# A change to a kernel

A Trainium2 kernel in raw Bass. Each change is traced through the code before it is run; then its result is given, and at the end why.

## The inputs

From the reference program:

~~~python
kernel_name = 'mk_recurrent_d1_jaxref_r8_89405d'
_drawn_inputs = setup_inputs
def setup_inputs(seed: int=0):
    np.random.seed(seed)
    _w = jnp.asarray
    def _L0_attn_setup():
        import jax, jax.numpy as jnp
        import numpy as np
        D = 128
        H = 16
        DH = D // H
        key = jax.random.key(seed)
        ks = jax.random.split(key, 7)
        s = 0.02
        return {'z': jax.random.normal(ks[0], (8, 128, D), dtype=jnp.float32), 'ln_w': jnp.ones((D,), dtype=jnp.float32), 'ln_b': jnp.zeros((D,), dtype=jnp.float32), 'W_qkv': jax.random.normal(ks[1], (D, 3 * D), dtype=jnp.float32) * s, 'b_qkv': jnp.zeros((3 * D,), dtype=jnp.float32), 'W_proj': jax.random.normal(ks[2], (D, D), dtype=jnp.float32) * s, 'b_proj': jnp.zeros((D,), dtype=jnp.float32)}
    _L0_attn_in = _L0_attn_setup()
    def _L0_ffn_setup():
        import jax, jax.numpy as jnp
        import numpy as np
        from jax import lax
        D = 128
        H = 512
        E = 8
        TOPK = 2
        key = jax.random.key(seed)
        ks = jax.random.split(key, 7)
        s = 0.02
        return {'x': jax.random.normal(ks[0], (2, 256, D), dtype=jnp.float32), 'W1': jax.random.normal(ks[1], (E, D, H), dtype=jnp.float32) * s, 'b1': jnp.zeros((E, H), dtype=jnp.float32), 'W2': jax.random.normal(ks[2], (E, H, D), dtype=jnp.float32) * s, 'b2': jnp.zeros((E, D), dtype=jnp.float32), 'Wr': jax.random.normal(ks[3], (D, E), dtype=jnp.float32) * s, 'br': jnp.zeros((E,), dtype=jnp.float32)}
    _L0_ffn_in = _L0_ffn_setup()
    _d = {'L0_attn_z': _L0_attn_in['z'], 'L0_attn_ln_w': _L0_attn_in['ln_w'], 'L0_attn_ln_b': _L0_attn_in['ln_b'], 'L0_attn_W_qkv': _L0_attn_in['W_qkv'], 'L0_attn_b_qkv': _L0_attn_in['b_qkv'], 'L0_attn_W_proj': _L0_attn_in['W_proj'], 'L0_attn_b_proj': _L0_attn_in['b_proj'], 'L0_ffn_W1': _L0_ffn_in['W1'], 'L0_ffn_b1': _L0_ffn_in['b1'], 'L0_ffn_W2': _L0_ffn_in['W2'], 'L0_ffn_b2': _L0_ffn_in['b2'], 'L0_ffn_Wr': _L0_ffn_in['Wr'], 'L0_ffn_br': _L0_ffn_in['br']}
    _x0 = _d['L0_attn_z']
    _d['L0_attn_z'] = jax.random.normal(jax.random.fold_in(jax.random.key(seed), 1), (4, 1024, 128), dtype=_x0.dtype)
    del _x0
    return _d
def setup_inputs(seed=0):
    import zlib
    import numpy as np
    out = dict(_drawn_inputs(seed))
    spreads = {'L0_attn_ln_w': (1.0, 0.6),
     'L0_attn_ln_b': (0.0, 0.8),
     'L0_attn_b_qkv': (0.0, 0.8),
     'L0_attn_b_proj': (0.0, 0.8),
     'L0_ffn_b1': (0.0, 0.8),
     'L0_ffn_b2': (0.0, 0.1),
     'L0_ffn_br': (0.0, 0.1)}
    factors = {'L0_attn_W_qkv': 8.0, 'L0_attn_W_proj': 8.0, 'L0_ffn_W1': 2.961, 'L0_ffn_W2': 2.671}
    for name, (base, spread) in spreads.items():
        noise = np.random.default_rng([zlib.crc32(name.encode()), seed]).standard_normal(out[name].shape)
        drawn = base * np.exp(spread * noise) if base else spread * noise
        out[name] = jnp.asarray(drawn.astype(out[name].dtype))
    for name, factor in factors.items():
        out[name] = (out[name] * factor).astype(out[name].dtype)
    return out
~~~

## The kernel

This version passes the check below. Parts that the changes do not touch are left out, as marked.

~~~python
from contextlib import ExitStack
import concourse.bass as bass
from concourse import mybir
ALU = mybir.AluOpType
ACT = mybir.ActivationFunctionType
AX = mybir.AxisListType
F32 = mybir.dt.float32
F32R = mybir.dt.float32r
BF16 = mybir.dt.bfloat16
I32 = mybir.dt.int32
P = 128
TG = 512
TT = TG // P
# ... lines 14 to 22 left out
class Chain:
    def __init__(self, eng, sem):
        self.eng, self.sem, self.n = eng, sem, 0
    def mark(self, ins):
        self.n += 1
        ins.then_inc(self.sem, 1)
# ... lines 29 to 39 left out
def attention_and_experts(nc, x, ln_w, ln_b, w_qkv, b_qkv, w_proj, b_proj, w1, b1, w2, b2, w_r, b_r, out):
    B, N, D = x.shape
    E, _, HID = w1.shape
    H = 16
    DH = D // H
    SCALE = float(DH) ** -0.5
    NG = B * N // TG
    HC = HID // P
    HT = E * HC
    KT = N // P
# ... lines 50 to 53 left out
    PAIRS = B * H // 2
    PB = H // 2
    QROWS = DH * SLOTS
    SROWS = QROWS + PARTS
    VR = DH + 1
# ... lines 59 to 66 left out
    assert D == P and N % TG == 0 and N // TG == 2 and HID % P == 0 and SROWS <= HALF
    x_g = x.rearrange("b (g t p) d -> (b g) p t d", p=P, t=TT)
    out_g = out.rearrange("b (g t p) d -> (b g) p t d", p=P, t=TT)
    q_dram = nc.dram_tensor("q_rows_dram", (B, D, SLOTS, N), BF16, kind="Internal").ap()
    k_dram = nc.dram_tensor("k_rows_dram", (B, D, SLOTS, N), BF16, kind="Internal").ap()
    w_dram = nc.dram_tensor("expert_w_dram", (NG, TT, E, P), F32, kind="Internal").ap()
    r_dram = nc.dram_tensor("rden_dram", (PAIRS, 2 * 2, TG), F32, kind="Internal").ap()
    m_dram = nc.dram_tensor("neg_max_dram", (PAIRS, NM, P), BF16, kind="Internal").ap()
    with ExitStack() as ctx:
# ... lines 76 to 79 left out
        xh = sb("xn_t_hi", [P, NG, TG], F32R)
        xl = sb("xn_t_lo", [P, NG, TG], F32R)
        ffn = sb("ffn_t", [P, NG, TG])
        v_sb = sb("v_sb", [P, B * KT, H, VR])
# ... lines 84 to 89 left out
        cols = sb("cols", [P, 64])
# ... lines 91 to 95 left out
        fs = lambda name, shape, dt=F32: sb(name, shape, dt, ffn_ctx)
        w1h = fs("w1_hi", [P, E, HID], F32R)
        w1l = fs("w1_lo", [P, E, HID], F32R)
        w2h = fs("w2_hi", [P, E, SC * D], F32R)
        w2l = fs("w2_lo", [P, E, SC * D], F32R)
        w2f = fs("w2_full", [P, E, D])
        wbc = fs("expert_w_bc", [P, WBR, TG])
        hh = fs("h_hi", [P, HR, TG], F32R)
        hl = fs("h_lo", [P, HR, TG], F32R)
        h32 = fs("h_split", [P, FR, TG])
        hf = fs("h_full", [P, 2, TG])
        prod = fs("prod", [P, 2, TG])
        acc = fs("acc", [P, TG])
        xz = fs("xz", [P, TT, D])
        xnT = fs("xn_t", [P, TG])
# ... lines 111 to 118 stand in the diff
        mv = fs("mean_var", [P, TT, 2])
        nwt = fs("newton", [P, 7, TT])
        guess = fs("guess", [P, TT], I32)
        lg = fs("logits", [P, TT, E])
        top = fs("top8", [P, TT, 8])
        rt = fs("router", [P, 6, TT, E])
        rs = fs("router_sum", [P, 2, TT])
        wT = xnT[0:TT * E, 0:P]
        gt = qkf[:, 0, :]
        rows = acc[0:48, 0:P]
        ffn_ctx.close()
        w_raw = ffn
        v_raw = v_sb[:, KT:, :, :].rearrange("p t h r -> p (t h r)")
        att_ctx = ExitStack()
        ats = lambda name, shape, dt=F32: sb(name, shape, dt, att_ctx)
        p_sb = ats("p_ring", [P, PR, 2, 2, TG])
        wp_sb = ats("wp_sb", [P, D])
        o_sb = ats("o_sb", [P, 2, TG])
        heads = ats("heads_t", [P, NG, TG])
        rden_t = ats("rden_t", [P, 2, 2, TG])
        den = ats("den", [P, 2, 2 * 2 * TG // P])
        rden = ats("rden", [P, 2, 2 * 2 * TG // P])
        wp_last = ats("wp_last", [2 * DH, D])
        rden_last = ats("rden_last", [P, 2, 2, TT])
        msa = ats("msa", [P, 2, TT, 2 * DH])
        msaT = ats("msa_t", [2 * DH, 2, TG])
        y = ats("y", [P, NG, TG])
        x_out = ats("x_out", [P, NG, TT, D])
        att_ctx.close()
# ... lines 148 to 153 stand in the diff
        early_bank = [bank[6], bank[7]]
        MAXES = [(p, t, c) for p in range(PAIRS) for t in range(NT) for c in range(2)]
        EARLY_PAIRS = 10
        EARLY = EARLY_PAIRS * 4 * NT
        BLOCKS = PAIRS * KT
        MAX_FROM = 2
        MAX_BLOCKS = BLOCKS - 2 * KT
        RING = []
        ring_at = {}
        ALL_SINGLES = [m + (hh,) for m in MAXES for hh in (1, 0)]
        SINGLES = ALL_SINGLES[EARLY:]
# ... lines 165 to 206 left out
        C_LNW, C_LNB, C_BQ, C_BK, C_BP = (HT + E + i for i in range(5))
        NROW = HT + E + 5
        BESIDE = NG - NG // B
        def col(i):
            return cols[:, i:i + 1]
        sems = {}
        def S(name):
            if name not in sems:
                sems[name] = sem("s_" + name)
            return sems[name]
        s_wbc = [sem(f"s_wbc{e}") for e in range(E)]
        def wait(eng, name, it, per, k):
            if isinstance(it, int):
                if it * per + k > 0:
                    eng.wait_ge(S(name), it * per + k)
            else:
                eng.wait_ge(S(name), it * per + k)
        def raw_slot(n):
            return n if n < RAW + RAW_V else n - RAW - RAW_V
        def raw(n):
            k = raw_slot(n)
            return w_raw[:, k, :] if k < RAW else v_raw[:, (k - RAW) * TG:(k - RAW + 1) * TG]
        def weights_lo(eng, n):
# ... lines 230 to 232 left out
            w = HID if n % 2 == 0 else SC * D
            eng.tensor_tensor(lo[:, e, :], raw(n)[:, 0:w], hi[:, e, :].bitcast(F32), ALU.subtract)\
                .then_inc(S("w_lo"), 1)
        def G(t, g):
            return t[:, g, :] if isinstance(g, int) else t[:, bass.ds(g, 1), :].rearrange("p a t -> p (a t)")
# ... lines 238 to 273 left out
        def expert_phase(experts, pre, first=None, extra=None):
            full = range(HT)
            extra = extra or {}
            for g in range(NG):
                now = {k: steps for k, steps in experts(g).items() if g or k not in AHEAD.values()}
# ... lines 279 to 286 left out
        def sp_weight(sp, n):
# ... lines 288 to 290 left out
            dst = raw(n)
            if n % 2 == 0:
                sp.dma_start(dst, w1[e, :, :]).then_inc(S(f"w_raw{slot}"), 16)
            else:
                sp.dma_start(dst[:, 0:SC * D].rearrange("p (c d) -> p c d", c=SC),
                             w2[e, 0:SC * P, :].rearrange("(c p) d -> p c d", p=P)).then_inc(S(f"w_raw{slot}"), 16)
        def sp_load_x(sp, g):
            wait(sp, "t2", g, 1, 0)
            src = x_g[g] if isinstance(g, int) else x_g[bass.ds(g, 1)].rearrange("a p t d -> (a p) t d")
            sp.dma_start(xz[:, :, :], src).then_inc(S("x"), 16)
        def sp_store_w(sp, g):
            wait(sp, "wT", g, 1, 1)
            dst = w_dram[g] if isinstance(g, int) else w_dram[bass.ds(g, 1)].rearrange("a t e p -> (a t) e p")
            sp.dma_start(dst.rearrange("t e p -> (t e) p"), wT).then_inc(S("w_st"), 16)
        def sp_store_qk(sp, g):
            b, half = g // 2, g % 2
            tokens = slice(half * TG, (half + 1) * TG) if isinstance(g, int) else bass.ds(half * TG, TG)
            def batch(t):
                return t[b] if isinstance(g, int) else t[bass.ds(b, 1)].rearrange("a r i t -> (a r) i t")
            wait(sp, "qp", g, 2, 1)
            dst = batch(q_dram)[:, :, tokens]
            sp.dma_start(dst[:, 0:3, :], qkp[:, 0, :, :]).then_inc(S("qp_st"), 16)
            sp.dma_start(dst[:, 3:5, :], qkp[:, 0, 0:2, :]).then_inc(S("qp_st"), 16)
            sp.dma_start(dst[:, 5:6, :], qkp[:, 0, 0:1, :]).then_inc(S("qp_st"), 16)
            wait(sp, "qp", g, 2, 2)
            dst = batch(k_dram)[:, :, tokens]
            sp.dma_start(dst[:, 0:2, :], qkp[:, 1, 0:2, :]).then_inc(S("qp_st"), 16)
            sp.dma_start(dst[:, 2:4, :], qkp[:, 1, 0:2, :]).then_inc(S("qp_st"), 16)
            sp.dma_start(dst[:, 4:6, :], qkp[:, 1, 0:3:2, :]).then_inc(S("qp_st"), 16)
        def sp_wbc(sp, g, e):
# ... lines 321 to 323 left out
            src = w_dram[g, :, e, :] if isinstance(g, int) else \
                w_dram[bass.ds(g, 1), :, e, :].rearrange("a t p -> (a t) p")
            sp.dma_start(wbc[:, e % WBR, :].rearrange("p (t c) -> p t c", t=TT), src.partition_broadcast(P))\
                .then_inc(s_wbc[e], 16)
        def sp_rows(sp, p, q_to, k_to, name):
            b, slot = p // PB, p % 2
            for hh in range(2):
                h = 2 * (p % PB) + hh
                rows = slice(HALF * hh, HALF * hh + QROWS)
                for t, to in ((q_dram, q_to[rows, slot, :]),
                              (k_dram, k_to[rows, slot, hh, :] if k_to is k_m else k_to[rows, slot, :])):
                    rows_of = t[b].rearrange("(h d) s t -> h (d s) t", d=DH)[h]
# ... lines 336 to 346 left out
        def sp_heads(sp, p):
            b, slot = p // PB, p % 2
            sp.wait_ge(S("oe"), p + 1)
            for hh in range(2):
                h = 2 * (p % PB) + hh
                for a in range(2):
                    at = VC * (2 * hh + a)
                    sp.dma_start(heads[DH * h:DH * (h + 1), 2 * b + a, :], o_sb[at:at + DH, slot, :])\
                        .then_inc(S(f"o_st{slot}"), 16)
            n = TG // den.shape[2]
            for t in range(4):
                sp.dma_start(den[t * n:(t + 1) * n, slot, :],
                             o_sb[VC * t + DH:VC * t + VR, slot, :].rearrange("a (n k) -> a n k", n=n))\
# ... lines 360 to 365 left out
        def sp_rden_in(sp, p):
# ... lines 367 to 370 left out
            for hh in range(2):
                h = 2 * (p % PB) + hh
                for a in range(2):
                    sp.dma_start(rden_t[DH * h:DH * (h + 1), b % 2, a, :],
                                 r_dram[p, 2 * hh + a, :].partition_broadcast(DH)).then_inc(S(f"r_ld{b}"), 16)
# ... lines 376 to 379 left out
        def sp_score_rows(sp, p):
            if p > 1:
                sp.wait_ge(S("S"), 2 * KT * (p - 1))
            sp_rows(sp, p, q_s, k_s, "st")
        @block.sync
        def _(sp):
            sp_load_x(sp, 0)
            for r0, r1, src in ((0, HT, b1.rearrange("e (c p) -> (e c) p", p=P)), (HT, HT + E, b2),
                                (C_LNW, C_LNW + 1, ln_w.rearrange("(a p) -> a p", a=1)),
                                (C_LNB, C_LNB + 1, ln_b.rearrange("(a p) -> a p", a=1)),
                                (C_BQ, C_BQ + 2, b_qkv[0:2 * D].rearrange("(a p) -> a p", p=P)),
# ... lines 391 to 403 stand in the diff
            sp_load_x(sp, 1)
            def spread_w(g, es=range(E)):
                for e in es:
                    sp_wbc(sp, g, e)
            for n in range(RAW + RAW_V, 2 * E):
                sp_weight(sp, n)
            sp_store_w(sp, 0)
            spread_w(0, range(WBR))
            sp_store_qk(sp, 0)
            spread_w(0, range(WBR, E))
            for g in range(1, NG):
# ... lines 415 to 441 left out
            sp.dma_start(wp_last[:, :], w_proj[D - 2 * DH:D, :]).then_inc(S("wp"), 16)
# ... lines 443 to 471 left out
        def _(pool):
# ... lines 473 to 478 left out
            def pre(g):
                def rest(w):
                    def step():
                        wait(pool, ("qf", "kf")[w], g, 1, 1)
                        pool.tensor_tensor(qkf[:, w, :], qkf[:, w, :], qkp[:, w, 0, :], ALU.subtract)\
                            .then_inc(S("r1"), 1)
                    return step
                def third(w):
                    def step():
                        wait(pool, "p1", g, 2, w + 1)
# ... lines 489 to 496 stand in the diff
                if p > 1:
                    pool.wait_ge(S("mT"), p - 1)
                r = nm[:, slot, :, :]
                part = [nmp[:, slot, :, i, :] for i in range(PARTS)]
                ch.mark(pool.tensor_copy(part[0], r))
                ch.sync()
                ch.mark(pool.tensor_tensor(r, r, part[0], ALU.subtract))
                ch.sync()
                ch.mark(pool.tensor_copy(part[1], r))
                ch.end()
                pool.tensor_tensor(part[2], r, part[1], ALU.subtract).then_inc(S("nmp"), 1)
            def newton(g, k):
                def step():
                    if g == 0 and k == 1:
                        return
                    y, hv, a = (nwt[:, i, :] for i in (1 if k == 1 else 4, 2, 3))
                    wait(pool, "guess", g, 2, k)
                    for n in range(NEWTON):
                        ch.mark(pool.tensor_tensor(a, y, y, ALU.mult))
                        ch.sync()
                        ch.mark(pool.tensor_tensor(a, a, hv, ALU.mult))
                        ch.sync()
                        ch.mark(pool.tensor_scalar(a, a, 1.5, None, ALU.add))
                        if n < NEWTON - 1:
                            ch.sync()
                            ch.mark(pool.tensor_tensor(y, y, a, ALU.mult))
                            ch.sync()
                    if k == 1:
                        ch.sync()
                        ch.mark(pool.tensor_tensor(y, y, a, ALU.mult))
                        ch.end()
                        pool.tensor_tensor(nwt[:, 5, :], nwt[:, 6, :], y, ALU.mult).then_inc(S("nwt"), 1)
                    else:
                        ch.end()
                        pool.tensor_tensor(y, y, a, ALU.mult).then_inc(S("nwt"), 1)
                return step
            def experts(g):
                def add(e):
                    def step():
# ... lines 536 to 538 left out
                        pool.tensor_tensor(acc[:, :], acc[:, :], prod[:, e % 2, :], ALU.add).then_inc(S("acc"), 1)
# ... lines 540 to 550 left out
                plan = {4 * e + 8: [add(e)] for e in range(1, E - 1)}
# ... lines 552 to 560 left out
            def value_ones():
                pool.wait_ge(S("w_lo"), 2 * E)
                pool.memset(v_sb[:, :, :, DH:VR], 1.0).then_inc(S("v_ones"), 1)
            def normalise_heads(b):
                last = b == B - 1
                rows = slice(0, D - 2 * DH) if last else slice(0, D)
# ... lines 567 to 569 left out
                for a in range(2):
                    g = 2 * b + a
                    pool.tensor_tensor(heads[rows, g, :], heads[rows, g, :], rden_t[rows, b % 2, a, :], ALU.mult)\
# ... lines 573 to 582 left out
            for p in range(EARLY_PAIRS, PAIRS):
                g = p - EARLY_PAIRS
                if g < NG:
                    pool.tensor_tensor(y[:, g, :], xh[:, g, :].bitcast(F32), xl[:, g, :].bitcast(F32),
                                       ALU.add).then_inc(S("xf"), 1)
# ... lines 588 to 592 left out
        def _(act):
            act.wait_ge(S("cols_t"), 1)
            act.activation(cols[:, 0:NROW], b7[:, 0:NROW], ACT.Copy).then_inc(S("cols"), 1)
            def weights_hi(n):
                e, slot = n // 2, raw_slot(n)
                hi = (w1h, w2h)[n % 2]
                act.wait_ge(S(f"w_raw{slot}"), 16 if slot == n else 32)
                w = HID if n % 2 == 0 else SC * D
                act.activation(hi[:, e, :], raw(n)[:, 0:w], ACT.Copy).then_inc(S("w_hi"), 1)
            def pre(g):
                def normalise():
                    wait(act, "nwt", g, 2, 1)
                    for t in range(TT):
                        i = act.activation(xz[:, t, :], xz[:, t, :], ACT.Identity, scale=nwt[:, 1, t:t + 1],
                                           bias=nwt[:, 5, t:t + 1])
                    i.then_inc(S("xn"), 1)
# ... lines 609 to 615 stand in the diff
                def z_t():
# ... lines 617 to 623 stand in the diff
                    wait(act, "nwt", g, 2, 2)
                    wait(act, "t1", g, 1, 1)
                    for t in range(TT):
                        i = act.activation(xz[:, t, :], xz[:, t, :], ACT.Copy, scale=nwt[:, 4, t:t + 1])
                    i.then_inc(S("zn"), 1)
                def qk(w):
                    def step():
                        wait(act, ("q", "k")[w], g, 1, 1)
                        wait(act, "qp", g, 2, w - 1)
                        if w == 0 and g > 1:
                            act.wait_ge(S("gated"), g - 1)
                        bk, bias = ((b5, C_BQ), (b6, C_BK))[w]
                        act.activation(qkf[:, w, :], bk[:, :], ACT.Identity, bias=col(bias))
                        wait(act, "qp_st", g, QP_ST, 0)
                        act.activation(qkp[:, w, 0, :], bk[:, :], ACT.Identity, bias=col(bias))\
                            .then_inc(S(("qf", "kf")[w]), 1)
                    return step
                def tanh():
                    wait(act, "dlt", g, 1, 1)
                    act.activation(rt[:, 1, :, :], rt[:, 0, :, :], ACT.Tanh, scale=0.5).then_inc(S("th"), 1)
                def w_t():
# ... lines 645 to 651 stand in the diff
                        wait(act, "h", g, HT, i + 1)
                        up = bank[i % 2][:, :]
                        if not split(i):
                            wait(act, "m2", g, HT, i + 1 - 2 * HC)
                            act.activation(hf[:, (i // HC) % 2, :], up, ACT.Gelu, bias=col(C_B1 + i))\
                                .then_inc(S("hf"), 1)
                            return
                        j = nth(i)
                        before = chunk(j - HR) if j >= HR else chunk(j - HR + HS) - HT
                        wait(act, "m2", g, HT, before + 1)
                        act.activation(hh[:, (g * HS + j) % HR, :], up, ACT.Gelu, bias=col(C_B1 + i))\
                            .then_inc(S("hh"), 1)
                        hl_done(act, g, chunk(j - FR) if j >= FR else chunk(j - FR + HS) - HT)
                        act.activation(h32[:, (g * HS + j) % FR, :], up, ACT.Gelu, bias=col(C_B1 + i))\
                            .then_inc(S("h32"), 1)
                    return step
                def gate():
                    wait(act, "acc", g, E - 1, E - 1)
                    act.wait_ge(S("qp"), 2 * (g + 2))
                    act.activation(gt, ffn[:, g, :], ACT.Tanh, scale=0.5).then_inc(S("gate"), 1)
# ... lines 672 to 675 left out
            def neg_max_t(p, early=False):
                m_tr = (b5 if early else ring_bank(("mT", p)))[0:NM, 0:P // 2].bitcast(BF16)
# ... lines 678 to 680 left out
                act.activation(nmT[:, p % 2, :], m_tr, ACT.Copy).then_inc(S("mTc"), 1)
# ... lines 682 to 686 left out
            def o_copy(p):
# ... lines 688 to 691 left out
                act.activation(o_sb[:, p % 2, :], o_bank[:, :], ACT.Copy).then_inc(S("oe"), 1)
            for n in range(BLOCKS):
                p, kt = divmod(n, KT)
                for a in range(2):
# ... lines 696 to 699 left out
                    act.activation(p_sb[:, n % PR, a, :, :].rearrange("p h t -> p (h t)"), scores_bank[s % 2],
                                   ACT.Exp, scale=SCALE).then_inc(S("P"), 1)
# ... lines 702 to 708 left out
            act.activation(msaT[:, 0, :], bank[0][0:2 * DH, :], ACT.Copy).then_inc(S("tmc_a"), 1)
        @block.tensor
        def _(pe):
            pe.wait_ge(S("ident"), 2)
            pe.wait_ge(S("rows"), 6 * 16)
            pe.transpose(b7[:, 0:NROW], rows[0:NROW, :], ident[0:NROW, 0:NROW]).then_inc(S("cols_t"), 1)
            def pre(g):
                def t1():
                    wait(pe, "xn", g, 1, 1)
                    wait(pe, "wT", g, 1, 0)
                    turned = sum(t < (g - 1) * HT + 9 for t in EARLY_TURN)
                    if turned:
                        pe.wait_ge(S("mTc"), turned)
                    for t in range(TT):
                        m = pe.transpose(b5[:, t * P:(t + 1) * P], xz[:, t, :], ident[:, :])
# ... lines 724 to 741 stand in the diff
                    pe.matmul(b5[:, :], wqkv_sb[:, 0:D], znT[:, :], start=True, stop=True).then_inc(S("q"), 1)
                    pe.matmul(b6[:, :], wqkv_sb[:, D:2 * D], znT[:, :], start=True, stop=True).then_inc(S("k"), 1)
                def w_t():
                    wait(pe, "w", g, 1, 1)
# ... lines 746 to 758 stand in the diff
                        if i == 0:
                            wait(pe, "xl", g, 1, 1)
                        if isinstance(g, int) and g == 0 and i % HC == 0:
                            n = 2 * (i // HC) + 2
                            pe.wait_ge(S("w_lo"), n)
                        gelu_done(pe, g, i - 2)
                        e, c = i // HC, i % HC
                        o = bank[i % 2][:, :]
                        ws = slice(c * P, (c + 1) * P)
                        pe.matmul(o, w1h[:, e, ws], G(xh, g), start=True, stop=False)
# ... lines 769 to 771 left out
                def down(i):
                    def step():
# ... lines 774 to 777 left out
                        ws = slice(c * D, (c + 1) * D)
                        if not split(i):
                            wait(pe, "hf", g, E, e + 1)
                            if isinstance(g, int) and g == 0 and e == 0:
# ... lines 782 to 796 left out
            def early_scores(m):
# ... lines 798 to 802 left out
                pe.matmul(early_bank[m % 2][:, :], q_m[:, p % 2, t * P:(t + 1) * P],
                          k_m[:, p % 2, hh, c * TG:(c + 1) * TG], start=True, stop=True).then_inc(S("M"), 1)
            def max_scores(u):
# ... lines 806 to 808 left out
                if u == 0:
                    pe.wait_ge(S("R"), EARLY)
                    pe.wait_ge(S("mTc"), EARLY_PAIRS)
                    pe.wait_ge(S("vd"), NG)
                ring_free(pe, ("max", u))
                rows = slice(HALF * hh, HALF * hh + QROWS)
                pe.matmul(ring_bank(("max", u))[:, :], q_m[rows, p % 2, t * P:(t + 1) * P],
                          k_m[rows, p % 2, hh, c * TG:(c + 1) * TG], start=True, stop=True).then_inc(S("M"), 1)
            def m_t(p, early=False):
# ... lines 818 to 822 left out
                m_tr = (b5 if early else ring_bank(("mT", p)))[0:NM, 0:P // 2].bitcast(BF16)
# ... lines 824 to 832 left out
            def scores(s, singles):
# ... lines 834 to 841 left out
                for hh in range(2):
                    rows = slice(HALF * hh, HALF * hh + SROWS)
                    i = pe.matmul(scores_bank[s % 2][:, hh * TG:(hh + 1) * TG], k_s[rows, slot, kt * P:(kt + 1) * P],
                                  q_s[rows, slot, a * TG:(a + 1) * TG], start=True, stop=True)
# ... lines 846 to 848 left out
            def pv(n):
# ... lines 850 to 859 left out
                for hh in range(2):
                    for a in range(2):
                        at = VC * (2 * hh + a)
                        i = pe.matmul(o_bank[at:at + VR, :], v_sb[:, b * KT + kt, 2 * (p % PB) + hh, :],
# ... lines 864 to 866 left out
            def last_out():
                pe.wait_ge(S("oe"), PAIRS)
                for j in range(TT):
# ... lines 870 to 872 left out
            def last_turn(a):
                pe.wait_ge(S("od"), 1)
                pe.wait_ge(S("P"), 2 * BLOCKS)
                for j in range(TT):
                    m = pe.transpose(bank[a][0:2 * DH, j * P:(j + 1) * P], msa[:, a, j, :], ident[:, :])
                m.then_inc(S("tm"), 1)
            def project(g):
# ... lines 880 to 885 left out
                rows = slice(0, D) if g < BESIDE else slice(0, D - 2 * DH)
# ... lines 887 to 893 left out
            def y_turn(g):
# ... lines 895 to 897 left out
                for t in range(TT):
# ... lines 899 to 936 left out
        def _(dve):
            ch = Chain(dve, S("dve_own"))
            def guess_rsqrt(g, k):
                def step():
                    v, y, hv = (nwt[:, i, :] for i in (0, 1 if k == 1 else 4, 2))
                    if k == 1:
                        ch.mark(dve.tensor_scalar(v, mv[:, :, 1], EPS, None, ALU.add))
                        ch.mark(dve.tensor_scalar(nwt[:, 6, :], mv[:, :, 0], -1.0, None, ALU.mult))
                    else:
                        wait(dve, "nwt", g, 2, 1)
                        r = nwt[:, 1, :]
                        ch.mark(dve.tensor_tensor(v, mv[:, :, 1], r, ALU.mult))
                        ch.sync()
                        ch.mark(dve.tensor_tensor(v, v, r, ALU.mult))
                        ch.sync()
                        ch.mark(dve.tensor_scalar(v, v, EPS, None, ALU.add))
                    ch.sync()
                    ch.mark(dve.tensor_scalar(guess[:, :], v.bitcast(I32), 1, None, ALU.logical_shift_right))
                    ch.mark(dve.tensor_scalar(hv, v, -0.5, None, ALU.mult))
                    ch.sync()
                    dve.tensor_scalar(y.bitcast(I32), guess[:, :], -1.0, float(RSQRT_GUESS), ALU.mult, ALU.add)\
                        .then_inc(S("guess"), 1)
                    if g == 0 and k == 1:
                        newton()
                return step
            def newton():
                y, hv, a = (nwt[:, i, :] for i in (1, 2, 3))
                dve.wait_ge(S("guess"), 1)
                for n in range(NEWTON):
                    ch.mark(dve.tensor_tensor(a, y, y, ALU.mult))
                    ch.sync()
                    ch.mark(dve.tensor_tensor(a, a, hv, ALU.mult))
                    ch.sync()
                    ch.mark(dve.scalar_tensor_tensor(y, a, 1.5, y, ALU.add, ALU.mult))
                    ch.sync()
                dve.tensor_tensor(nwt[:, 5, :], nwt[:, 6, :], y, ALU.mult).then_inc(S("nwt"), 1)
            def spread(t0, t1):
                def step():
                    for t in range(t0, t1):
                        i = dve.bn_stats(st1[:, t, :], xz[:, t, :])
                    ch.mark(i)
                return step
            def moments():
                ch.sync()
                for t in range(TT):
                    i = dve.bn_aggr(mv[:, t, :], st1[:, t, :])
                ch.mark(i)
                ch.sync()
            def pre(g):
                def x_here():
                    wait(dve, "x", g, 16, 16)
                def low_x():
                    wait(dve, "xh", g, 1, 1)
# ... lines 990 to 997 stand in the diff
                        i = dve.max(top[:, t, :], lg[:, t, :])
                    ch.mark(i)
                    ch.sync()
                    dve.tensor_tensor(rt[:, 0, :, :], lg[:, :, :], top[:, :, 0:1].broadcast_to([P, TT, E]),
                                      ALU.subtract).then_inc(S("dlt"), 1)
                    ch.mark(dve.tensor_tensor(rt[:, 2, :, :], lg[:, :, :], top[:, :, 1:2].broadcast_to([P, TT, E]),
                                              ALU.is_ge))
                def router_weights():
                    wait(dve, "th", g, 1, 1)
                    ch.mark(dve.tensor_scalar(rt[:, 3, :, :], rt[:, 1, :, :], 1.0, None, ALU.add))
                    ch.mark(dve.tensor_scalar(rt[:, 4, :, :], rt[:, 1, :, :], -1.0, 1.0, ALU.mult, ALU.add))
                    ch.sync()
                    ch.mark(dve.reciprocal(rt[:, 4, :, :], rt[:, 4, :, :]))
                    ch.sync()
                    ch.mark(dve.tensor_tensor(rt[:, 3, :, :], rt[:, 3, :, :], rt[:, 4, :, :], ALU.mult))
                def router_sum():
                    ch.sync()
                    ch.mark(dve.tensor_tensor(rt[:, 3, :, :], rt[:, 3, :, :], rt[:, 2, :, :], ALU.mult))
                    ch.sync()
                    ch.mark(dve.tensor_reduce(rs[:, 0, :], rt[:, 3, :, :], AX.X, ALU.add))
                    ch.sync()
                    ch.mark(dve.reciprocal(rs[:, 1, :], rs[:, 0, :]))
                def router_done():
                    ch.end()
                    wait(dve, "wt", g, 1, 0)
                    dve.tensor_tensor(rt[:, 5, :, :], rt[:, 3, :, :],
                                      rs[:, 1, :].unsqueeze(2).broadcast_to([P, TT, E]), ALU.mult)\
                        .then_inc(S("w"), 1)
                def second(w):
                    def step():
# ... lines 1028 to 1046 stand in the diff
                        j = nth(i)
                        wait(dve, "h32", g, HS, j + 1)
                        before = chunk(j - HR) if j >= HR else chunk(j - HR + HS) - HT
                        wait(dve, "m2", g, HT, before + 1)
                        dve.tensor_tensor(hl[:, (g * HS + j) % HR, :], h32[:, (g * HS + j) % FR, :],
                                          hh[:, (g * HS + j) % HR, :].bitcast(F32), ALU.subtract)\
                            .then_inc(S("hl_v"), 1)
                    return step
                def combine(e):
                    def step():
                        wait(dve, "m2", g, HT, (e + 1) * HC)
                        if isinstance(g, int):
# ... lines 1059 to 1065 left out
                        dst = prod[:, e % 2, :] if e else acc[:, :]
                        dve.scalar_tensor_tensor(dst, bank[2 + e % 2][:, :], col(C_B2 + e), wbc[:, e % WBR, :],
                                                 ALU.add, ALU.mult).then_inc(S("stt"), 1)
                    return step
                def total():
                    wait(dve, "stt", g, E, E)
                    wait(dve, "acc", g, E - 1, E - 2)
                    dve.tensor_tensor(G(ffn, g), acc[:, :], prod[:, (E - 1) % 2, :], ALU.add).then_inc(S("acc"), 1)
                def gated():
                    wait(dve, "gate", g, 1, 1)
                    dve.scalar_tensor_tensor(ffn[:, g, :], gt, 1.0, ffn[:, g, :], ALU.add, ALU.mult)\
# ... lines 1077 to 1096 left out
                halves = [mx[:, p % MXR, c, :].rearrange("p (h t) -> p h t", h=2) for c in range(2)]
                dve.tensor_tensor(nm[:, p % 2, :, :], halves[0], halves[1], ALU.min).then_inc(S("mn"), 1)
            def early_max(m):
                def step():
                    p, t, c, hh = ALL_SINGLES[m]
                    if p >= MXR and (t, c, hh) == (0, 0, 1):
                        dve.wait_ge(S("mn"), p - MXR + 1)
                    dve.wait_ge(S("M"), m + 1)
                    dve.tensor_reduce(mx[:, p % MXR, c, hh * NT + t:hh * NT + t + 1], early_bank[m % 2], AX.X, ALU.max,
                                      negate=True).then_inc(S("R"), 1)
                return step
# ... lines 1108 to 1114 stand in the diff
                beside.setdefault(EARLY_AT[m], []).append(early_max(m))
            for p in range(EARLY_PAIRS):
                beside.setdefault(EARLY_MIN[p], []).append(lambda p=p: half_min(p))
            prepare_first(pre, experts, {12: lo(range(2)), 14: lo([2]), 17: lo([3]), 21: lo(range(4, RAW))}, AHEAD_V)
            expert_phase(experts, pre, first={2 * (n - RAW) + 6: lo([n]) for n in range(RAW, 2 * E)}, extra=beside)
            def head_rden(p):
                slot = p % 2
                dve.wait_ge(S(f"den{slot}"), 64 * (p // 2 + 1))
                if p > 1:
                    dve.wait_ge(S(f"r_st{slot}"), 16 * (p // 2))
                dve.reciprocal(rden[:, slot, :], den[:, slot, :]).then_inc(S("rd"), 1)
            def last_head_out():
                dve.wait_ge(S("ot"), 1)
                turned = o_bank[:, :].rearrange("p (j h a r) -> p h a j r", h=2, a=2, r=VC)
                dve.reciprocal(rden_last[:, :, :, :], turned[:, :, :, :, DH]).then_inc(S("rd"), 1)
                dve.wait_ge(S("rd"), PAIRS)
                for hh in range(2):
                    i = dve.tensor_tensor(msa[:, :, :, DH * hh:DH * (hh + 1)], turned[:, hh, :, :, 0:DH],
                                          rden_last[:, hh, :, :].unsqueeze(3).broadcast_to([P, 2, TT, DH]), ALU.mult)
                i.then_inc(S("od"), 1)
            def last_copy():
                dve.wait_ge(S("tm"), 2)
                dve.tensor_copy(msaT[:, 1, :], bank[1][0:2 * DH, :]).then_inc(S("tmc"), 1)
            def sum_y(g):
                wait(dve, "tp", 0, 0, g + 1)
                wait(dve, "xf", 0, 0, g + 1)
                dve.scalar_tensor_tensor(y[:, g, :], project_bank(g)[:, :], col(C_BP), y[:, g, :],
                                         ALU.add, ALU.add).then_inc(S("y"), 1)
            def gate_y(g):
# ... lines 1144 to 1148 left out
                dve.tensor_tensor(y[:, g, :], y[:, g, :], ffn[:, g, :], ALU.mult).then_inc(S("yg"), 1)
            def finish(g):
# ... lines 1151 to 1153 left out
                dst = x_out[:, g, :, :]
                dve.scalar_tensor_tensor(dst, y_bank(g)[:, :].rearrange("p (t d) -> p t d", d=D),
                                         0.5 if g < NG - 1 else 1.0, dst,
                                         ALU.mult, ALU.add).then_inc(S("ty"), 1)
# ... lines 1158 to 1161 left out
            dve.wait_ge(S("vd"), NG)
# ... lines 1163 to 1206 left out
~~~

## The check

Each version is built for the chip and then run in the instruction-level simulator with its race detector on. The run must end, and the outputs must be finite and agree with the reference within bounds. A version can fail by a data race, a semaphore race, a deadlock, NaN or inf, wrong values, a read of memory that it has not written, or a refusal by the build. The simulator fills memory that was never written with NaN and refuses most reads of bytes that still belong to an earlier tile.

## Change 1, to the kernel above

~~~diff
--- before.py
+++ after.py
@@ -111,8 +111,8 @@
         znT = fs("zn_t", [P, TG])
         qkf = fs("qk_full", [P, 2, TG])
         qkp = fs("qk_parts", [P, 2, PARTS, TG], BF16)
-        wqkv_sb = fs("wqkv_sb", [P, 3 * D])
-        wr_sb = fs("wr_sb", [P, E])
+        wqkv_sb = fs("wqkv_sb", [P, 3 * D + E])
+        wvr_sb = wqkv_sb[:, 2 * D:3 * D + E]
         bv_bc = fs("bv_bc", [P, D])
         br_bc = fs("br_bc", [P, E])
         st1 = fs("bn_parts", [P, TT, 6])
@@ -148,6 +148,8 @@
         psum = ctx.enter_context(nc.psum_tensor("psum", [P, 8 * TG], F32))
         bank = [psum[:, i * TG:(i + 1) * TG] for i in range(8)]
         b5, b6, b7 = bank[5], bank[4], bank[7]
+        lv_at = 5 * TG - (D + E)
+        lv = psum[:, lv_at:lv_at + TT * (D + E)].rearrange("p (t c) -> p t c", c=D + E)
         scores_bank = [psum[:, 2 * i * TG:(2 * i + 2) * TG] for i in range(2)]
         o_bank = bank[4]
         ring = [bank[5], bank[6], bank[7]]
@@ -391,13 +393,13 @@
                                 (C_BP, C_BP + 1, b_proj.rearrange("(a p) -> a p", a=1))):
                 sp.dma_start(rows[r0:r1, :], src).then_inc(S("rows"), 16)
             sp_weight(sp, 0)
-            sp.dma_start(wr_sb[:, :], w_r).then_inc(S("const"), 16)
+            sp.dma_start(wqkv_sb[:, 3 * D:3 * D + E], w_r).then_inc(S("wr"), 16)
             sp_weight(sp, 1)
-            sp.dma_start(wqkv_sb[:, :], w_qkv).then_inc(S("const"), 16)
-            sp.dma_start(br_bc[:, :], b_r.partition_broadcast(P)).then_inc(S("const"), 16)
+            sp.dma_start(wqkv_sb[:, 0:3 * D], w_qkv).then_inc(S("wqkv"), 16)
+            sp.dma_start(br_bc[:, :], b_r.partition_broadcast(P)).then_inc(S("br"), 16)
+            sp.dma_start(bv_bc[:, :], b_qkv[2 * D:3 * D].partition_broadcast(P)).then_inc(S("bv"), 16)
             for n in (2, 3):
                 sp_weight(sp, n)
-            sp.dma_start(bv_bc[:, :], b_qkv[2 * D:3 * D].partition_broadcast(P)).then_inc(S("const"), 16)
             sp.dma_start(w2f[:, :, :], w2.rearrange("e (c p) d -> p e c d", p=P)[:, :, SC, :]).then_inc(S("w2f"), 16)
             for n in range(4, RAW + RAW_V):
                 sp_weight(sp, n)
@@ -489,8 +491,8 @@
                         pool.tensor_tensor(qkp[:, w, 2, :], qkf[:, w, :], qkp[:, w, 1, :], ALU.subtract)\
                             .then_inc(S("qp"), 1)
                     return step
-                return {4: [newton(g, 1)], 10: [newton(g, 2)], 21: [rest(0)], 22: [rest(1)],
-                        25: [third(0)], 26: [third(1)]}
+                return {4: [newton(g, 1)], 10: [newton(g, 2)], 22: [rest(0)], 23: [rest(1)],
+                        26: [third(0)], 27: [third(1)]}
             def neg_parts(p):
                 slot = p % 2
                 pool.wait_ge(S("mn"), p + 1)
@@ -609,7 +611,7 @@
                 def x_t():
                     wait(act, "t1", g, 1, 1)
                     wait(act, "xl", g, 1, 0)
-                    wait(act, "lg", g, 1, 0)
+                    wait(act, "lv", g, 1, 0)
                     wait(act, "w_st", g, 16, 0)
                     act.activation(xnT[:, :], b5[:, :], ACT.Copy).then_inc(S("xnT"), 1)
                     act.activation(xh[:, g, :], b5[:, :], ACT.Copy).then_inc(S("xh"), 1)
@@ -617,7 +619,7 @@
                     if isinstance(g, int) and g == 0:
                         act.wait_ge(S("cols"), 1)
                     wait(act, "t2", g, 1, 1)
-                    wait(act, "v", g, 1, 0)
+                    wait(act, "k", g, 1, 0)
                     act.activation(znT[:, :], b6[:, :], ACT.Identity, scale=col(C_LNW), bias=col(C_LNB))\
                         .then_inc(S("znT"), 1)
                 def z_scale():
@@ -645,7 +647,12 @@
                     wait(act, "wt", g, 1, 1)
                     wait(act, "w_st", g, 16, 0)
                     act.activation(wT, b5[0:TT * E, 0:P], ACT.Copy).then_inc(S("wT"), 1)
-                return {7: [normalise], 10: [x_t], 13: [z_scale], 15: [z_t], 17: [tanh], 19: [qk(0)], 21: [qk(1)], 23: [w_t]}
+                def value_weights():
+                    act.wait_ge(S("lnb_v"), 1)
+                    act.activation(wvr_sb[:, 0:D], wvr_sb[:, 0:D], ACT.Copy, scale=col(C_LNW))\
+                        .then_inc(S("wv"), 1)
+                return {7: [normalise], 9: [value_weights] if g == 0 else [], 10: [x_t], 13: [z_scale], 17: [z_t, tanh],
+                        20: [qk(0)], 22: [qk(1)], 24: [w_t]}
             def experts(g):
                 def gelu(i):
                     def step():
@@ -724,18 +731,24 @@
                     m.then_inc(S("t1"), 1)
                 def t2():
                     wait(pe, "zn", g, 1, 1)
-                    wait(pe, "vd", g, 1, 0)
+                    wait(pe, "vd", g, 1, 1)
                     for t in range(TT):
                         m = pe.transpose(b6[:, t * P:(t + 1) * P], xz[:, t, :], ident[:, :])
                     m.then_inc(S("t2"), 1)
-                def logits():
+                def value_bias():
+                    pe.wait_ge(S("cols"), 1)
+                    pe.wait_ge(S("wqkv"), 16)
+                    pe.matmul(b7[:, 0:D], col(C_LNB).broadcast_to([P, P]), wqkv_sb[:, 2 * D:3 * D],
+                              start=True, stop=True).then_inc(S("lnb_v"), 1)
+                def logits_and_values():
                     wait(pe, "xh", g, 1, 1)
+                    wait(pe, "kf", g, 1, 0)
                     if g == 0:
-                        pe.wait_ge(S("const"), 4 * 16)
+                        pe.wait_ge(S("wr"), 16)
+                        pe.wait_ge(S("wv"), 1)
                     for t in range(TT):
-                        m = pe.matmul(b5[:, t * E:(t + 1) * E], xnT[:, t * P:(t + 1) * P], wr_sb[:, :],
-                                      start=True, stop=True)
-                    m.then_inc(S("lg"), 1)
+                        m = pe.matmul(lv[:, t, :], xnT[:, t * P:(t + 1) * P], wvr_sb, start=True, stop=True)
+                    m.then_inc(S("lv"), 1)
                 def qk():
                     wait(pe, "znT", g, 1, 1)
                     wait(pe, "dlt", g, 1, 1)
@@ -746,13 +759,7 @@
                     wait(pe, "qf", g, 1, 1)
                     pe.transpose(b5[0:TT * E, 0:P], rt[:, 5, :, :].rearrange("p t e -> p (t e)"), ident[:, :])\
                         .then_inc(S("wt"), 1)
-                def v():
-                    wait(pe, "kf", g, 1, 1)
-                    for t in range(TT):
-                        m = pe.matmul(b6[:, t * P:(t + 1) * P], znT[:, t * P:(t + 1) * P], wqkv_sb[:, 2 * D:3 * D],
-                                      start=True, stop=True)
-                    m.then_inc(S("v"), 1)
-                return {9: [t1], 12: [logits], 15: [t2], 18: [qk], 21: [w_t], 25: [v]}
+                return {8: [value_bias] if g == 0 else [], 9: [t1], 12: [logits_and_values], 16: [t2], 19: [qk], 22: [w_t]}
             def experts(g):
                 def up(i):
                     def step():
@@ -990,8 +997,10 @@
                     dve.tensor_tensor(G(xl, g), xnT[:, :], G(xh, g).bitcast(F32), ALU.subtract)\
                         .then_inc(S("xl"), 1)
                 def router_top():
-                    wait(dve, "lg", g, 1, 1)
-                    ch.mark(dve.tensor_tensor(lg[:, :, :], b5[:, 0:TT * E].rearrange("p (t e) -> p t e", e=E),
+                    wait(dve, "lv", g, 1, 1)
+                    if g == 0:
+                        dve.wait_ge(S("br"), 16)
+                    ch.mark(dve.tensor_tensor(lg[:, :, :], lv[:, :, D:D + E],
                                               br_bc[:, :].unsqueeze(1).broadcast_to([P, TT, E]), ALU.add))
                     ch.sync()
                     for t in range(TT):
@@ -1028,19 +1037,26 @@
                         wait(dve, "r1", g, 2, w + 1)
                         dve.tensor_copy(qkp[:, w, 1, :], qkf[:, w, :]).then_inc(S("p1"), 1)
                     return step
+                def value_bias():
+                    dve.wait_ge(S("lnb_v"), 1)
+                    dve.wait_ge(S("bv"), 16)
+                    dve.tensor_tensor(bv_bc[:, :], b7[:, 0:D], bv_bc[:, :], ALU.add).then_inc(S("bv_done"), 1)
                 def values():
-                    wait(dve, "v", g, 1, 1)
+                    wait(dve, "lv", g, 1, 1)
+                    if g == 0:
+                        dve.wait_ge(S("bv_done"), 1)
+                    wait(dve, "nwt", g, 2, 2)
                     if g == 2:
                         dve.wait_ge(S("w_lo"), 2 * E)
-                    dst = v_sb[:, g * TT:(g + 1) * TT, :, 0:DH] if isinstance(g, int) else \
-                        v_sb[:, bass.ds(g * TT, TT), :, 0:DH]
-                    dve.tensor_tensor(dst, b6[:, :].rearrange("p (t h d) -> p t h d", h=H, d=DH),
-                                      bv_bc[:, :].rearrange("p (h d) -> p h d", h=H).unsqueeze(1)
-                                      .broadcast_to([P, TT, H, DH]), ALU.add).then_inc(S("vd"), 1)
+                    for t in range(TT):
+                        i = dve.scalar_tensor_tensor(
+                            v_sb[:, g * TT + t, :, 0:DH], lv[:, t, 0:D].rearrange("p (h d) -> p h d", h=H),
+                            nwt[:, 4, t:t + 1], bv_bc[:, :].rearrange("p (h d) -> p h d", h=H), ALU.mult, ALU.add)
+                    i.then_inc(S("vd"), 1)
                 return {0: [x_here, spread(0, 1)], 1: [spread(1, 4)], 3: [moments, guess_rsqrt(g, 1)],
-                        7: [guess_rsqrt(g, 2)], 12: [low_x], 15: [router_top],
+                        7: [guess_rsqrt(g, 2)], 11: [value_bias] if g == 0 else [], 12: [low_x], 14: [values, router_top],
                         17: [router_weights], 18: [router_sum], 19: [router_done],
-                        24: [second(0)], 25: [second(1)], 28: [values]}
+                        25: [second(0)], 26: [second(1)]}
             def experts(g):
                 def low_h(i):
                     def step():
@@ -1108,7 +1124,7 @@
             def lo(ns):
                 return [lambda n=n: weights_lo(dve, n) for n in ns]
             def o_zero():
-                dve.wait_ge(S("vd"), NG)
+                dve.wait_ge(S("kf"), NG)
                 dve.memset(o_bank[:, :], 0.0).then_inc(S("o_zero"), 1)
             beside = {(NG - 1) * HT + 2: [o_zero]}
             for m in range(EARLY):
~~~

### Trace

1. The diff, in order:
 - Allocation: `wr_sb` goes; `wqkv_sb` grows to 392 columns; `wvr_sb` is its columns 256 to 391.
 - PSUM: `lv_at = 5 * TG - (D + E)` and the view `lv` of four 136-column blocks.
 - SP: `const` splits into `wr`, `wqkv`, `br`, `bv`; the `bv_bc` load moves earlier.
 - Pool: `rest` and `third` each move one step later.
 - ACT: `x_t` waits `lv`; `z_t` waits `k`; new `value_weights`; steps move.
 - PE: `t2` waits `vd` at g+1; new `value_bias` in `b7`; `logits_and_values` replaces `logits`; `v` goes.
 - DVE: `router_top` reads `lv`; new `value_bias`; `values` moves from step 28 to 14, ahead of `router_top`; `o_zero` waits `kf`.

2. Layout of `lv`. 5*512 - 136 = 2424. Block t=0 is columns 2424 to 2559, which is bank 4 columns 376 to 511. Blocks 1, 2 and 3 end at 2695, 2831 and 2967, all inside bank 5 (2560 to 3071). No matmul crosses a bank. But `b5, b6, b7 = bank[5], bank[4], bank[7]`, so block 0 lies in `b6`: its values in columns 376 to 503 and its logits in 504 to 511.

3. New weights. `value_bias` on PE waits `cols` and `wqkv`, reads raw W_v, and increments `lnb_v`. `value_weights` waits `lnb_v` before it scales `wvr_sb[:, 0:D]` in place, so the raw read comes first. `logits_and_values` waits `wr` 16 and `wv` 1, which cover columns 384 to 391 and the scaled W_v. `qk` reads columns 0 to 255 on the same PE queue, behind the `wqkv` wait. The former joint wait on `const` is thus replaced for every printed reader: `br` is waited in `router_top`, `bv` in DVE `value_bias`. Whether left-out lines name `const` is not visible.

4. Algebra. `xnT` holds the once-normalised input; the second normalisation multiplies by `nwt[:, 4, t]`, then ln_w and ln_b. Hence v = r2 * (xn @ (ln_w * W_v)) + ln_b @ W_v + b_v. The `values` operation multiplies by `nwt[:, 4, t:t + 1]` and adds `bv_bc`, which already includes ln_b @ W_v. `wait(dve, "nwt", g, 2, 2)` covers the finished r2. The values are right if the operands are intact.

5. Operands. `scalar_tensor_tensor` has one PSUM tensor, an SBUF pointer scalar and one SBUF tensor, which respects the Trainium skill's PSUM page limit of one PSUM tensor input per VectorE instruction. Pool gains no PSUM access. `wqkv_sb` occupies the columns of the two old tensors together, so space does not grow.

6. Does `logits_and_values` overwrite anything live? In bank 5, `xh` of g+1 shows that `x_t` has read t1's result. In bank 4, `wait(pe, "kf", g, 1, 0)` shows that the previous group's k has been read by ACT; at g=0 there is no earlier printed use. `xnT` is guarded before `x_t` overwrites it again by `wait(act, "lv", g, 1, 0)`. These close.

7. `b7` at g=0: the old transpose result is read by ACT before `cols`, which PE waits. DVE reads the new 128 columns and marks `bv_done`; `values` follows on DVE and increments `vd`, which `t2` needs. No cycle arises: PE reaches `logits_and_values` before `t2`, and DVE's `values` needs `lv`, `bv_done` and `nwt` 2, none of which depends on `t2`.

8. Who holds bank 4 when `t2` writes it? `t2` transposes into `b6[:, t * P:(t + 1) * P]`; its last trip writes columns 384 to 511. Its waits are `zn` at g+1 and `vd` at g+1. DVE runs `14: [values, router_top]`. The last `values` instruction increments `vd`, and only afterwards does `router_top` issue its add over `lv[:, :, D:D + E]`. For t=0 that add reads bank 4 columns 504 to 511. The count `vd` = g+1 therefore says nothing about this read.

9. Does another wait close it? At g=0, `zn` comes from `z_scale`, which waits `nwt` 2 and `t1` 1; neither depends on `router_top`. ACT's `tanh`, which waits `dlt`, is at step 17, after `z_scale` at 13. PE's wait on `dlt` stands in `qk`, at step 19, behind `t2` at 16. `ch.mark` on the add increments DVE's own semaphore, which no printed PE line waits on. So after `vd` reaches 1, PE may write `b6` while DVE has yet to read columns 504 to 511 of it.

10. Could expert work order it? For g at 1 or later, `up` and `down` steps between 12 and 16 might wait on a DVE product made after `router_top`; those lines are partly left out. At g=0, `prepare_first` is left out too, but its DVE extras shown at 12 are before the read, and a printed `up` waits `xl` and `w_lo`, whose first two increments also come before it. Nothing printed supplies the order.

11. The overlap is of the same bytes, and of the same bank and quadrants too. The Trainium skill's PSUM page says that a TensorE write and a VectorE read on one bank and quadrant at once raise a collision, with no arbitration. In the old code all logits were in `b5`, and the next `b5` writer, `qk`, waits `dlt`; moving block 0 into bank 4 left that protection behind.

12. Other places. `q` into `b5` waits `dlt`, and `t2` before it waited `vd`, so blocks 1 to 3 are safe. `z_t` waits `k`, which follows q and k reads of `znT`. `o_zero` on DVE waits `kf` at NG, which covers ACT and, through `k` and the `dlt` wait in `qk`, both DVE readers. `values` at g=2 waits `w_lo` 2E before it writes the part of `v_sb` used as `v_raw`. The left-out early use of `b5` through `m_t` cannot be judged.

13. Weighing: the arithmetic, legality and progress hold. The one fault is certain in the ordering from group 0: `t2` writes bank 4 with no order against `router_top`'s logits read. The race detector should report it before any wrong output is compared.

Verdict before the run: it fails with a data race (chance of passing: 10 in 100).

### Result

The version failed with a data race.

~~~text
PsumBankConflict: PSUM bank conflict (core 0): PE WRITE(psum) and the earlier DVE READ(psum) both use PSUM bank 4, partitions 0-31, and nothing orders them: the earlier instruction is DVE instruction #38 and engine PE is only synchronized with DVE instructions through #37.
Prior Instruction I-13302 : DVE TensorTensor wait:S[s_br]>=16 out=[dt.float32@logits_set:[[32, 128], [1, 32]]] in=[dt.float32@psum_set+2552:[[4096, 128], [136, 4], [1, 8]], dt.float32@br_bc_set:[[8, 128], [0, 4], [1, 8]]] op=AluOpType.add  update:S[s_dve_own]++1
Current Instruction I-5681 :  PE Matmult wait:S[s_vd]>=1 out=[dt.float32@psum_set+2048:[[4096, 128], [1, 128]]] in=[dt.float32@ident_set:[[128, 128], [1, 128]], dt.float32@xz_set:[[512, 128], [1, 128]]] start_tensor_calc=True stop_tensor_calc=True is_transpose=True tile_size=(128, 128) tile_position=(0, 0) 
~~~

## Trying a fix

Steps 8 and 9 found this fault. The message's DVE TensorTensor I-13302, instruction #38, is `router_top`'s add over `lv`; PE's I-5681 is the first `t2` transpose, whose `s_vd` wait orders it only through #37. `t2` needs `dlt` at g+1, signalled after that add has finished.

~~~diff
--- before.py
+++ after.py
@@ -733,4 +733,5 @@
                     wait(pe, "zn", g, 1, 1)
                     wait(pe, "vd", g, 1, 1)
+                    wait(pe, "dlt", g, 1, 1)
                     for t in range(TT):
                         m = pe.transpose(b6[:, t * P:(t + 1) * P], xz[:, t, :], ident[:, :])
~~~

DVE increments `dlt` only after `ch.sync()` has covered the add, so `t2` can no longer touch bank 4 during the logits read. The `dlt` chain needs `lv`, `br` and DVE's own work, none of which needs `t2`, so no printed cycle arises. The later `dlt` wait in `qk` stays harmless. The remaining risk is a hidden fault in the left-out early use of `b5` or the left-out schedule constants. Chance of passing: 80 in 100.

The patched version passed the check.

The pass confirms that `wait(pe, "dlt", g, 1, 1)` orders `t2` behind the logits read; the patched version was not run on a chip. It cures the fault, though `t2` now also waits for the maxima and the subtraction, an overlap given up. The forecast's `dlt` chain is incomplete: `router_top` also stands behind `values`, with `wait(dve, "nwt", g, 2, 2)`. Its risks in left-out lines were guesses.

## Why change 1 failed

The Trainium skill's PSUM page decides the case: TensorE and VectorE may not access one bank and quadrant at once, whatever the columns. Before the change all logits lay in `b5`, whose next writer `qk` waits `dlt`, and `b6` held z, k and values in turn, the last of them released by `vd`. The reported transpose writes columns 0 to 127 of bank 4, so that pair shares the bank and not the bytes; only the fourth transpose also reaches the logits in columns 504 to 511. On a chip an overlap in time raises `PSUM_COLLISION`, and the colliding read mostly gets wrong data; if the fourth transpose landed before the read, the read would get transposed data in place of logits. Neither was run on a chip.

The trace in hindsight. The trace's forecast of a data race was right, and steps 8 and 9 decided it. The layout numbers of step 2 hold: 2424, 2559, 2695, 2831, 2967, and columns 504 to 511. Step 10 rested partly on left-out lines of `up`, `down` and `prepare_first`; the message settles that doubt for the reported pair. The doubts of steps 3 and 12, on hidden uses of `const` and on the `m_t` use of `b5`, are eased by the pass of the patched version, which shows no failure from them in the simulator.

To carry over. When a change moves part of a result into another PSUM bank, list every access that other engines make to the same quadrants of that bank, and check that the waits of its next writer, directly or through a chain, cover all the earlier ones, including an access issued after the instruction that raises the semaphore.
